# A change to a kernel

A Trainium2 kernel in raw Bass. Each change is traced through the code before it is run; then its result is given, and at the end why.

## The inputs

The reference program's inputs, by name, type and shape:

~~~text
L0_attn_hidden_states: float32 [4, 2048, 256]
L0_attn_in_proj_w: float32 [1024, 256]
L0_attn_conv_w: float32 [512, 4]
L0_attn_conv_b: float32 [512]
L0_attn_x_proj_w: float32 [96, 512]
L0_attn_dt_proj_w: float32 [512, 64]
L0_attn_dt_proj_b: float32 [512]
L0_attn_A_log: float32 [512, 16]
L0_attn_D_param: float32 [512]
L0_attn_out_proj_w: float32 [256, 512]
L0_ffn_wqkv: float32 [2, 256, 1536]
L0_ffn_q_scale: float32 [2, 64]
L0_ffn_k_scale: float32 [2, 64]
L0_ffn_wo: float32 [2, 512, 256]
L0_ffn_ln_g: float32 [2, 256]
L0_ffn_ln_b: float32 [2, 256]
L0_ffn_w1: float32 [2, 256, 1364]
L0_ffn_b1: float32 [2, 1364]
L0_ffn_w2: float32 [2, 682, 256]
L0_ffn_b2: float32 [2, 256]
L1_attn_Wq: float32 [256, 256]
L1_attn_bq: float32 [256]
L1_attn_Wk: float32 [256, 256]
L1_attn_bk: float32 [256]
L1_attn_Wv: float32 [256, 256]
L1_attn_bv: float32 [256]
L1_attn_gamma: float32 [256]
L1_attn_beta: float32 [256]
L1_ffn_gate_w: float32 [64, 256]
L1_ffn_gate_b: float32 [64]
L1_ffn_w1: float32 [64, 176, 256]
L1_ffn_w2: float32 [64, 256, 176]
L1_ffn_w3: float32 [64, 176, 256]
L1_ffn_ws1: float32 [352, 256]
L1_ffn_ws2: float32 [256, 352]
L1_ffn_ws3: float32 [352, 256]
~~~

## The kernel

This version passes the check below. Parts that the changes do not touch are left out, as marked.

~~~python
from contextlib import ExitStack
import numpy as np
import concourse.bass as bass
from concourse import mybir
from concourse.alu_op_type import AluOpType as ALU
F32 = mybir.dt.float32
BF16 = mybir.dt.bfloat16
I32 = mybir.dt.int32
ACT = mybir.ActivationFunctionType
AX = mybir.AxisListType
P = 128
B, L, D = 4, 2048, 256
T = B * L
NT = T // P
WPB = L // P
CH = 512
CT = CH // P
NC = T // CH
DH = D // P
# ... lines 20 to 23 left out
HID = int(D * 4 * 2 / 3)
NJ = -(-HID // P)
# ... lines 26 to 30 left out
SLOTS = 70
NS = 5
DI, NST, WC, R = 512, 16, 4, 64
Q = DI // P
CPB = L // CH
# ... lines 36 to 46 left out
BJ = -(-HID // NJ)
# ... lines 48 to 54 left out
def program(nc, A, out, book):
# ... lines 56 to 65 left out
    def rows(stage, slot, n, shift=0):
        at = (stage * SLOTS + slot) * P + shift
        return xs[at:at + n, :]
    with ExitStack() as top:
        def const(name, shape, dt=F32):
            return top.enter_context(nc.sbuf_tensor(name, shape, dt))
        ident = const("ident", [P, P])
# ... lines 73 to 77 left out
        with nc.cleanup_on_exit(), ExitStack() as ctx:
            mamba(nc, ctx, A, rows, x_in, ssm_out, ident, mhalf)
        for l in range(NL):
            with nc.cleanup_on_exit(), ExitStack() as ctx:
                attention(nc, ctx, A, rows, tabs, l, ident, identb, mhalf, xb_d)
            with nc.cleanup_on_exit(), ExitStack() as ctx:
                gated(nc, ctx, A, rows, l, ident, mhalf)
        with nc.cleanup_on_exit(), ExitStack() as ctx:
            route(nc, ctx, A, rows, x_in, ssm_out, xb_d, x1_d, xn1_d, y_d, kv_d, ident, mhalf, zrow)
        with nc.cleanup_on_exit(), ExitStack() as ctx:
            experts(nc, ctx, A, xb_d, y_d, ident)
        with nc.cleanup_on_exit(), ExitStack() as ctx:
            final(nc, ctx, A, x1_d, xn1_d, y_d, kv_d, out_rows, ident, mhalf)
def allocators(nc, ctx, tag=""):
    def sb(name, shape, dt=F32):
        return ctx.enter_context(nc.sbuf_tensor(name + tag, shape, dt))
    def ps(name, cols):
        return ctx.enter_context(nc.psum_tensor(name + tag, [P, cols], F32))
    def sem(name):
        return nc.alloc_semaphore(name + tag)
    return sb, ps, sem
def setup(nc, ctx, A, rows, tabs, ident, identb, mhalf, zrow):
    sb, ps, sem = allocators(nc, ctx)
# ... lines 101 to 104 left out
        sem(n) for n in ("id0", "zrow", "tab_load", "ltab", "zeros", "tabs"))
    s_id1 = sem("id1")
    with nc.Block() as block:
        @block.gpsimd
        def _(pool):
            pool.memset(zrow[:], 0.0).then_inc(s_zrow, 1)
            pool.memset(mhalf[:], -0.5)
            pool.memset(ident[:], 0.0)
            pool.memset(identb[:], 0.0).then_inc(s_id0, 1)
            pool.wait_ge(s_id0, 1)
            for m in (ident, identb):
# ... lines 116 to 118 left out
        def _(dve):
            dve.wait_ge(s_load, 16 * (1 + 6 * NL))
            for l in range(NL):
                dve.tensor_tensor(out=ltab[:, l], in0=base[:], in1=fac[:, l:l + 1, :].to_broadcast([P, WPB, 4 * DK]),
                                  op=ALU.mult).then_inc(s_ltab, 1)
        @block.sync
        def _(sp):
            sp.dma_start(base[:], A["c_rotary"].rearrange("w p c -> p w c")).then_inc(s_load, 16)
            for l in range(NL):
                for q, nm in enumerate(("L0_ffn_q_scale", "L0_ffn_k_scale")):
                    s = A[nm][l:l + 1, :]
                    o = 2 * q * DK
                    for dst, src in ((o, s), (o + DK, s[:, HK:DK]), (o + DK + HK, s[:, 0:HK])):
                        n = src.shape[1]
                        sp.dma_start(fac[:, l, dst:dst + n], src.to_broadcast([P, n])).then_inc(s_load, 16)
            sp.wait_ge(s_zrow, 1)
            for s in range(NS - 1):
                for b in range(B):
                    sp.dma_start(rows(s, tile_slot(b * WPB), 1, -1), zrow[0:1, :]).then_inc(s_zeros, 16)
            for l in range(NL):
                sp.wait_ge(s_ltab, l + 1)
                sp.dma_start(tabs[l * L:(l + 1) * L, :].rearrange("(w p) c -> p w c", p=P),
                             ltab[:, l]).then_inc(s_tabs, 16)
            sp.wait_ge(s_zeros, 16 * (NS - 1) * B)
# ... lines 143 to 158 stand in the diff
    xT = sb("mxT", [P, DH, CH])
# ... lines 160 to 200 stand in the diff
                ins.then_inc(done, 1)
            def in_x(f, q):
                if q < 2:
# ... lines 204 to 307 stand in the diff
        def _(act):
            def turn(f):
                act.wait_ge(s_tr, f + 1)
                for h in range(DH):
                    ins = act.activation(xT[:, h], p_f[h][:], ACT.Copy)
                ins.then_inc(s_xT, 1)
            def in_x(f, q):
                if q == 0:
                    act.wait_ge(s_carry, f + 1)
                act.wait_ge(s_inx, 4 * f + q + 1)
# ... lines 318 to 354 stand in the diff
                act.wait_ge(s_ea, f + 1)
                act.activation(ee[:], ee[:], ACT.Ln, bias=one[:]).then_inc(s_ln, 1)
            def front(f, n):
# ... lines 358 to 400 stand in the diff
                act.wait_ge(s_op, 2 * e + half + 1)
                act.activation(so[:, 2 * half:2 * half + 2].rearrange("p j d -> p (j d)"), p_f[half][:],
                               ACT.Copy).then_inc(s_so, 1)
# ... lines 404 to 423 stand in the diff
        def _(dve):
            def norm_a(c):
                dve.wait_ge(s_x, 16 * (c + 1))
                for j in range(CT):
                    ins = dve.bn_stats(nst[:, j], xin[:, j])
                ins.then_inc(s_nst, 1)
                dve.wait_ge(s_nst, c + 1)
                for j in range(CT):
                    ins = dve.bn_aggr(nmv[:, j], nst[:, j])
                ins.then_inc(s_nmv, 1)
                dve.wait_ge(s_nmv, c + 1)
                dve.tensor_scalar(nrs[:], nmv[:, :, 1], 1e-5, None, ALU.add).then_inc(s_nva, 1)
            def norm_b(c):
                dve.wait_ge(s_nrs, c + 1)
                for j in range(CT):
                    ins = dve.tensor_scalar(xin[:, j], xin[:, j], nmv[:, j, 0:1], nrs[:, j:j + 1], ALU.subtract,
                                            ALU.mult)
                ins.then_inc(s_nrm, 1)
# ... lines 442 to 577 stand in the diff
                if c > 0:
                    sp.wait_ge(s_tr, c)
                    sp.wait_ge(s_sxn, 16 * c)
                sp.dma_start(xin[:], tiles(x_in[c * CH:(c + 1) * CH, :])).then_inc(s_x, 16)
            def store_xn(c):
                sp.wait_ge(s_nrm, c + 1)
                sp.dma_start(tiles(rows(0, chunk_slot(c), CH)), xin[:]).then_inc(s_sxn, 16)
# ... lines 585 to 618 stand in the diff
    wo = sb("wo", [P, INNER // P, D])
    hx = [sb(f"hx{k}", [P, D]) for k in range(2)]
    tab = [sb(f"tab{k}", [P, 4, DK]) for k in range(2)]
    msk = [sb(f"msk{k}", [P, 2 * P], BF16) for k in range(2)]
    res = [sb(f"res{k}", [P, D]) for k in range(2)]
    xo = [sb(f"xo{k}", [P, D]) for k in range(2)]
    hT = sb("hT", [P, DH, P])
    sq = sb("sq", [P, 2 * INNER])
    n2 = [sb(f"n2{k}", [P, 2 * H]) for k in range(2)]
    rn = [sb(f"rn{k}", [P, 2 * H]) for k in range(2)]
# ... lines 629 to 637 left out
    p_qk, p_v, p_s, p_t, p_o = (ps(n, w) for n, w in (
# ... lines 639 to 642 left out
    s_w, s_none, s_zeros, s_zeroed = (sem(n) for n in ("a_weights", "a_none", "a_zeros", "a_zeroed"))
# ... lines 644 to 659 left out
    with nc.Block() as block:
        @block.tensor
        def _(pe):
            def turn_in(f):
# ... lines 664 to 666 left out
                for c in range(DH):
                    ins = pe.transpose(p_v[:, c * P:(c + 1) * P], hx[f % 2][:, c * P:(c + 1) * P], ident[:])
# ... lines 669 to 691 left out
            def scores(t, half):
# ... lines 693 to 706 left out
                for a in range(2):
                    for w, there in enumerate((qkT[(t - 1) % RING], here)):
                        for g in range(2):
                            c = (2 * half + a) * P
                            at = ((2 * g + a) * 2 + w) * P
# ... lines 712 to 745 left out
            def project(t):
                pe.wait_ge(s_oTe, t + 1)
                for c in range(INNER // P):
                    ins = pe.matmul(p_o[:, 0:D], oT[:, c * P:(c + 1) * P], wo[:, c, :], start=(c == 0),
                                    stop=(c == INNER // P - 1))
                ins.then_inc(s_wo, 1)
# ... lines 752 to 778 left out
        def _(act):
            def turn_out(t):
# ... lines 781 to 783 left out
                act.activation(oT[:], p_o[:], ACT.Copy).then_inc(s_oTe, 1)
            def turn_in(f):
# ... lines 786 to 788 left out
                act.activation(hT[:].rearrange("p c t -> p (c t)"), p_v[:, 0:D], ACT.Copy).then_inc(s_hTe, 1)
# ... lines 790 to 803 left out
            def turn_prob(t, half):
# ... lines 805 to 809 left out
                act.activation(tf[:, 0:INNER], p_t[:, 0:INNER], ACT.Copy).then_inc(s_pa[half], 1)
            def turn_qk(f):
# ... lines 812 to 814 left out
                act.activation(qkT[f % RING][:], p_qk[:], ACT.Copy).then_inc(s_qkTe, 1)
# ... lines 816 to 820 left out
            def values(f):
# ... lines 822 to 824 left out
                act.activation(vv[f % RING][:], p_v[:], ACT.Copy).then_inc(s_ve, 1)
# ... lines 826 to 852 left out
        def _(dve):
            def divide(t):
# ... lines 855 to 860 left out
                dve.tensor_tensor(out=o_sb[:].rearrange("p (h c) -> p h c", h=H),
                                  in0=p_o[:].rearrange("p (h c) -> p h c", h=H),
                                  in1=rden[:].unsqueeze(2).to_broadcast([P, H, DK]), op=ALU.mult).then_inc(s_o, 1)
# ... lines 864 to 876 left out
            def residual(t):
# ... lines 878 to 881 left out
                dve.tensor_tensor(out=xo[t % 2][:], in0=p_o[:, 0:D], in1=res[t % 2][:], op=ALU.add).then_inc(s_xo, 1)
# ... lines 883 to 889 left out
            def rotate(f):
# ... lines 891 to 907 left out
                dve.tensor_reduce(n2[k][:], sq[:].rearrange("p (h c) -> p h c", c=DK), AX.X, ALU.add).then_inc(s_n2, 1)
# ... lines 909 to 946 left out
        def _(sp):
            def load_tile(f):
# ... lines 949 to 955 left out
                at = (l * WPB + f % WPB) * P
# ... lines 957 to 985 left out
def gated(nc, ctx, A, rows, l, ident, mhalf):
    sb, ps, sem = allocators(nc, ctx, f"_{l}")
    w1 = sb("w1", [P, DH, 2 * HID])
    w2 = sb("w2", [BJ, NJ, D])
    b1 = sb("b1", [BJ, 2, NJ])
    b2 = sb("b2", [P, D])
# ... lines 992 to 995 left out
    st, mv, rstd = sb("gst", [P, CT, 6]), sb("gmv", [P, CT, 2]), sb("grstd", [P, CT])
# ... lines 997 to 1001 left out
    s_w = sem("g_weights")
    s_h, s_r, s_out = ([sem(f"g_{n}{k}") for k in range(2)] for n in ("h", "r", "out"))
    s_tr, s_w1, s_w2, s_gelu = (sem("g_" + n) for n in ("tr", "w1", "w2", "gelu"))
    s_st, s_mv, s_var, s_rs, s_norm, s_hT, s_hid, s_y, s_rb = (
        sem("g_" + n) for n in ("st", "mv", "var", "rs", "norm", "hT", "hid", "y", "rb"))
    with nc.Block() as block:
        @block.sync
        def _(sp):
# ... lines 1010 to 1017 left out
            for j in range(NJ):
                n = BLK[j]
                sp.dma_start(w2[0:n, j, :], A["L0_ffn_w2"][l, j * BJ:j * BJ + n, :]).then_inc(s_w, 16)
                for q in range(2):
                    at = q * HID + j * BJ
# ... lines 1023 to 1092 left out
        def _(dve):
# ... lines 1094 to 1119 left out
            def gate(c, j):
                n, k = BLK[j], j % 2
                if j == 0 and c > 0:
                    dve.wait_ge(s_w2, 2 * c)
                dve.wait_ge(s_gelu, NJ * c + j + 1)
                dve.scalar_tensor_tensor(out=hid[0:n, j], in0=p_a[k][0:n, :], scalar=b1[0:n, 0, j:j + 1],
                                         in1=gg[k][0:n, :], op0=ALU.add, op1=ALU.mult).then_inc(s_hid, 1)
# ... lines 1127 to 1161 left out
def route(nc, ctx, A, rows, x_in, ssm_out, xb_d, x1_d, xn1_d, y_d, kv_d, ident, mhalf, zrow):
    sb, ps, sem = allocators(nc, ctx)
    x, s0, f0 = sb("rx", [P, CT, D]), sb("rs0", [P, CT, D]), sb("rf0", [P, CT, D])
    st, mv, rs = sb("rst", [P, CT, 6]), sb("rmv", [P, CT, 2]), sb("rrs", [P, CT])
    xe = [sb(f"xe{k}", [P, CT, EXT]) for k in range(2)]
    xT = sb("rxT", [P, DH, CH])
# ... lines 1168 to 1171 left out
    cs = sb("rcs", [P, CT, 2, D])
# ... lines 1173 to 1199 left out
    p_h = [ps(f"rp_h{k}", CH) for k in range(2)]
    lg = p_l[:, 0:CT * NE].rearrange("p (j e) -> p j e", j=CT)
    s_w, s_x, s_cs, s_sx1, s_sz, s_kvo, s_y0 = (
        sem("r_" + n) for n in ("weights", "x", "cs", "sx1", "sz", "kvo", "y0"))
    s_sxn, s_disp = ([sem(f"r_{n}{k}") for k in range(2)] for n in ("sxn", "disp"))
    s_tr, s_kp, s_ksum, s_kvsum, s_lg, s_pos, s_sp, s_z = (
        sem("r_" + n) for n in ("tr", "kp", "ksum", "kvsum", "lg", "pos", "sp", "z"))
    s_sf, s_xT, s_kg, s_vg, s_lex, s_sg, s_zs = (sem("r_" + n) for n in ("sf", "xT", "kg", "vg", "lex", "sg", "zs"))
    s_sm, s_x1, s_st, s_mv, s_va, s_ln, s_ka, s_krs, s_kvst, s_lmx, s_lsub = (
        sem("r_" + n) for n in ("sm", "x1", "st", "mv", "va", "ln", "ka", "krs", "kvst", "lmx", "lsub"))
    s_lsum, s_lrec, s_sc, s_sb, s_m8, s_m6, s_mr, s_mkf, s_mb, s_ms, s_ma = (
        sem("r_" + n) for n in ("lsum", "lrec", "sc", "sb", "m8", "m6", "mr", "mkf", "mb", "ms", "ma"))
    s_sl, s_sw, s_s8, s_so, s_idx, s_tk, s_tw, s_sh = (
# ... lines 1213 to 1571 left out
def experts(nc, ctx, A, xb_d, y_d, ident):
    sb, ps, sem = allocators(nc, ctx)
    EB, U, AHEAD = EI // 2, 8, 4
# ... lines 1575 to 1577 left out
    xT = [sb(f"exT{k}", [P, DH, P]) for k in range(2)]
# ... lines 1579 to 1583 left out
    s_x, s_w, s_add = ([sem(f"e_{n}{k}") for k in range(U)] for n in ("x", "w", "add"))
    s_tr, s_up, s_dn, s_xT, s_sg, s_far, s_idx, s_hd, s_yb = (
# ... lines 1586 to 1682 left out
def final(nc, ctx, A, x1_d, xn1_d, y_d, kv_d, out_rows, ident, mhalf):
    sb, ps, sem = allocators(nc, ctx)
    xn, x1, ym = ([sb(f"{n}{k}", [P, CT, D]) for k in range(CPB)] for n in ("fxn", "fx1", "fym"))
    cs = [sb(f"fcs{k}", [P, CT, 2, D]) for k in range(2)]
    kv = sb("fkv", [P, 2 * D])
    xT = sb("fxT", [P, DH, CH])
# ... lines 1689 to 1698 left out
    st, mv, rs = sb("fst", [P, CT, 6]), sb("fmv", [P, CT, 2]), sb("frs", [P, CT])
    p_tr, p_q, p_t2, p_o = (ps(n, CT * D) for n in ("fp_tr", "fp_q", "fp_t2", "fp_o"))
    s_w, s_kv, s_ones = (sem("f_" + n) for n in ("weights", "kv", "ones"))
    s_xn, s_x1, s_ym = ([sem(f"f_{n}{k}") for k in range(CPB)] for n in ("xn", "x1", "ym"))
    s_cs, s_out = ([sem(f"f_{n}{k}") for k in range(2)] for n in ("cs", "out"))
    s_tr, s_qp, s_t2, s_o, s_xT, s_qg, s_qrT, s_sy = (
        sem("f_" + n) for n in ("tr", "qp", "t2", "o", "xT", "qg", "qrT", "sy"))
    s_qa, s_qrs, s_zz, s_ze, s_rz, s_os, s_re, s_st, s_mv, s_va, s_ln, s_ga, s_be, s_sy1 = (
        sem("f_" + n) for n in ("qa", "qrs", "zz", "ze", "rz", "os", "re", "st", "mv", "va", "ln", "ga", "be", "sy1"))
    s_qr, s_zt, s_rs, s_fin = (sem("f_" + n) for n in ("qr", "zt", "rs", "fin"))
    with nc.Block() as block:
# ... lines 1710 to 1742 left out
        def _(pe):
            def queries(f):
# ... lines 1745 to 1755 left out
                for j in range(CT):
                    dst = p_q[:, j * D:(j + 1) * D]
# ... lines 1758 to 1901 left out
    half = np.arange(0, DK, 2, dtype=np.float32)
# ... lines 1903 to 1907 left out
    scale = base[None, :] ** ((t - L // 2) / np.float32(P // 2)).astype(np.float32)[:, None]
    scale = np.concatenate([scale, scale], axis=-1)
# ... lines 1910 to 1917 left out
    sel = np.broadcast_to((np.arange(96)[:, None] % 32 == np.arange(32)[None, :])[:, :, None], (96, 32, P))
# ... lines 1919 to 1936 left out
        A = {k: nc.dram_tensor(f"in_{k}", v.shape, mybir.dt.from_np(v.dtype), kind="ExternalInput").ap()
             for k, v in arrays.items()}
# ... lines 1939 to 1942 left out
~~~

## The check

Each version is built for the chip and then run in the instruction-level simulator with its race detector on. The run must end, and the outputs must be finite and agree with the reference within bounds. A version can fail by a data race, a semaphore race, a deadlock, NaN or inf, wrong values, a read of memory that it has not written, or a refusal by the build. The simulator fills memory that was never written with NaN and refuses most reads of bytes that still belong to an earlier tile.

## Change 1, to the kernel above

~~~diff
--- before.py
+++ after.py
@@ -143,16 +143,20 @@
             sp.wait_ge(s_tabs, 16 * NL)
 def mamba(nc, ctx, A, rows, x_in, ssm_out, ident, mhalf):
     sb, ps, sem = allocators(nc, ctx)
-    NB, LAG = 4, 2
+    NG, BANKS, STEPS = 4, 4, Q * 4
+    TILES = STEPS * 4
+    dl_d = nc.dram_tensor("delta_rows", [2, DI, CH], F32).ap()
+    du_d = nc.dram_tensor("drive_rows", [2, DI, CH], F32).ap()
+    bc_d = nc.dram_tensor("bc_rows", [2, 2 * NST, CH], F32).ap()
     w_in = sb("w_in", [P, DH, 2 * DI])
     w_xp = sb("w_xp", [P, Q, R + 2 * NST])
-    w_bc = sb("w_bc", [P, Q, 3, 2 * NST])
     w_dt = sb("w_dt", [R, DI])
     w_out = sb("w_out", [P, Q, D])
     cw = sb("cw", [P, Q, WC])
     cb, dtb, dpar = (sb(n, [P, Q]) for n in ("cb", "dtb", "dpar"))
-    am = sb("am", [P, Q, NST])
-    sel = sb("sel", [96, 2 * NST, P], BF16)
+    am = sb("am", [P, Q, 4, NG])
+    skipw = sb("skipw", [P, Q, P])
+    fold = sb("fold", [P, 32])
     one = sb("one", [P, 1])
     xin = sb("xin", [P, CT, D])
     nst, nmv, nrs = sb("nst", [P, CT, 6]), sb("nmv", [P, CT, 2]), sb("nrs", [P, CT])
@@ -160,41 +164,43 @@
     xr = sb("xr", [P, Q, WC - 1 + CH])
     cv = sb("cv", [P, Q, CH])
     xd = sb("xd", [R, CH])
-    bc, bcr = sb("bc", [96, CH]), sb("bcr", [96, CH])
-    bct = sb("bct", [96, CH], BF16)
-    bc3 = [sb(f"bc3{k}", [96, CH], BF16) for k in range(2)]
-    ee = sb("ee", [P, Q, CH])
-    uu, sz, dl, du, da = ([sb(f"{n}{k}", [P, Q, CH]) for k in range(2)] for n in ("uu", "sz", "dl", "du", "da"))
-    hh = [sb(f"hh{k}", [P, Q, CH]) for k in range(NB)]
-    cs = [sb(f"cs{k}", [P, CH]) for k in range(NB)]
-    hlast = sb("hlast", [P, NST, Q])
+    bcs = sb("bcs", [96, CH])
+    ee, dl, du = (sb(n, [P, Q, CH]) for n in ("ee", "dl", "du"))
+    uu, sz = ([sb(f"{n}{k}", [P, Q, CH]) for k in range(2)] for n in ("uu", "sz"))
+    brep, crep = ([sb(f"{n}{k}", [P, NG, CH]) for k in range(2)] for n in ("brep", "crep"))
+    dlrep, durep = ([sb(f"{n}{k}", [P, 4, CH]) for k in range(2)] for n in ("dlrep", "durep"))
+    db, hh = ([sb(f"{n}{k}", [P, 4, CH]) for k in range(2)] for n in ("db", "hh"))
+    hlast = sb("hlast", [P, TILES])
     so = sb("so", [P, CT, D])
-    p_acc = ps("p_acc", Q * CH)
-    p_b, p_c = ps("p_b", CH), ps("p_c", CH)
+    p_h = ps("p_h", BANKS * CH)
+    p_acc, p_cv = ps("p_acc", CH), ps("p_cv", CH)
     p_f = [ps(f"p_f{k}", CH) for k in range(2)]
-    s_w, s_x, s_sxn, s_st = (sem(n) for n in ("m_weights", "m_x", "m_sxn", "m_st"))
-    s_one, s_aexp, s_nst, s_nmv, s_nva, s_nrs, s_nrm = (
-        sem("m_" + n) for n in ("one", "aexp", "nst", "nmv", "nva", "nrs", "nrm"))
-    s_aneg = sem("m_aneg")
-    s_tr, s_inx, s_inz, s_xp, s_bc, s_dt, s_bn, s_cn, s_ac, s_op = (
-        sem("m_" + n) for n in ("tr", "inx", "inz", "xp", "bc", "dt", "bn", "cn", "ac", "op"))
-    s_xT, s_xr, s_zr, s_u, s_xd, s_bcs, s_rl, s_ea, s_ln, s_sz, s_ex, s_ce, s_so = (
-        sem("m_" + n) for n in ("xT", "xr", "zr", "u", "xd", "bcs", "rl", "ea", "ln", "sz", "ex", "ce", "so"))
-    s_carry, s_tap, s_b1, s_r1, s_b2, s_r2, s_b3c, s_sp, s_du, s_db, s_sc, s_yu = (
-        sem("m_" + n) for n in ("carry", "tap", "b1", "r1", "b2", "r2", "b3c", "sp", "du", "db", "sc", "yu"))
-    s_hl, s_hc, s_yz = (sem("m_" + n) for n in ("hl", "hc", "yz"))
+    s_w, s_x, s_sxn, s_st, s_dw, s_bw = (sem("m_" + n) for n in ("weights", "x", "sxn", "st", "dw", "bw"))
+    s_rep, s_bcr = ([sem(f"m_{n}{k}") for k in range(2)] for n in ("rep", "bcr"))
+    s_one, s_aexp, s_aneg, s_skipw, s_fold = (sem("m_" + n) for n in ("one", "aexp", "aneg", "skipw", "fold"))
+    s_nst, s_nmv, s_nva, s_nrs, s_nrm = (sem("m_" + n) for n in ("nst", "nmv", "nva", "nrs", "nrm"))
+    s_tr, s_inx, s_inz, s_xp, s_dt, s_ac, s_op = (sem("m_" + n) for n in ("tr", "inx", "inz", "xp", "dt", "ac", "op"))
+    s_xT, s_xr, s_zr, s_u, s_sz, s_xd, s_rl, s_ea, s_ln, s_hl, s_ex, s_so = (
+        sem("m_" + n) for n in ("xT", "xr", "zr", "u", "sz", "xd", "rl", "ea", "ln", "hl", "ex", "so"))
+    s_carry, s_tap, s_cv, s_sc, s_hc, s_yz = (sem("m_" + n) for n in ("carry", "tap", "cv", "sc", "hc", "yz"))
+    s_sp, s_du, s_db = (sem("m_" + n) for n in ("sp", "du", "db"))
+    def kept(i):
+        b, at = i // (CPB * TILES), i % (CPB * TILES)
+        return b * (CPB - 1) * TILES + at + 1
     with nc.Block() as block:
         @block.tensor
         def _(pe):
             def turn(f):
+                if f > 0:
+                    pe.wait_ge(s_rl, 4 * f)
+                if f > 2:
+                    pe.wait_ge(s_so, 2 * (f - 2))
                 pe.wait_ge(s_nrm, f + 1)
-                if f > 0:
-                    pe.wait_ge(s_zr, 4 * f)
                 for h in range(DH):
                     for j in range(CT):
                         ins = pe.transpose(p_f[h][:, j * P:(j + 1) * P], xin[:, j, h * P:(h + 1) * P], ident[:])
                 ins.then_inc(s_tr, 1)
-            def project(f, q, o, done):
+            def project(q, o, done):
                 for h in range(DH):
                     ins = pe.matmul(p_f[q % 2][:], w_in[:, h, o + q * P:o + (q + 1) * P], xT[:, h], start=(h == 0),
                                     stop=(h == DH - 1))
@@ -204,104 +210,78 @@
                     pe.wait_ge(s_xT, f + 1)
                 else:
                     pe.wait_ge(s_xr, 4 * f + q - 1)
-                project(f, q, 0, s_inx)
+                project(q, 0, s_inx)
             def in_z(f, q):
                 if q < 2:
                     pe.wait_ge(s_xr, 4 * f + q + 3)
-                    if f > 1:
-                        pe.wait_ge(s_so, 2 * (f - 2) + q + 1)
                 else:
-                    pe.wait_ge(s_rl, 4 * f + q + 1)
-                project(f, q, DI, s_inz)
+                    pe.wait_ge(s_zr, 4 * f + q - 1)
+                project(q, DI, s_inz)
             def x_proj(f, k):
-                pe.wait_ge(s_zr, 4 * f + 2)
+                if f > 1:
+                    pe.wait_ge(s_so, 2 * (f - 2) + 2)
                 pe.wait_ge(s_u, f + 1)
                 for q in range(Q):
-                    ins = pe.matmul(p_f[0][0:R, :], w_xp[:, q, 0:R], uu[k][:, q], start=(q == 0), stop=(q == Q - 1))
+                    ins = pe.matmul(p_f[0][0:96, :], w_xp[:, q, :], uu[k][:, q], start=(q == 0), stop=(q == Q - 1))
                 ins.then_inc(s_xp, 1)
-            def bc_proj(f, k):
-                for q in range(Q):
-                    ins = pe.matmul(p_f[1][0:96, :], w_bc[:, q].rearrange("p r n -> p (r n)"), uu[k][:, q],
-                                    start=(q == 0), stop=(q == Q - 1))
-                ins.then_inc(s_bc, 1)
             def dt_proj(f, q):
-                if q == 0:
-                    pe.wait_ge(s_xd, f + 1)
-                elif q == 1:
-                    pe.wait_ge(s_bcs, f + 1)
-                else:
+                pe.wait_ge(s_xd, f + 1)
+                if q >= 2:
                     pe.wait_ge(s_rl, 4 * f + q - 1)
-                pe.matmul(p_f[q % 2][:], w_dt[:, q * P:(q + 1) * P], xd[:], start=True, stop=True).then_inc(s_dt, 1)
+                pe.matmul(p_f[(q + 1) % 2][:], w_dt[:, q * P:(q + 1) * P], xd[:], start=True, stop=True).then_inc(s_dt, 1)
             def front(f, n):
                 k = f % 2
                 if n == 0:
                     turn(f)
-                elif n in (1, 2):
-                    in_x(f, 2 * n - 2)
-                    in_x(f, 2 * n - 1)
-                elif n == 5:
+                    in_x(f, 0)
+                    in_x(f, 1)
+                elif n == 1:
+                    in_x(f, 2)
+                    in_x(f, 3)
                     in_z(f, 0)
                     in_z(f, 1)
+                elif n == 2:
+                    in_z(f, 2)
+                    in_z(f, 3)
+                elif n == 7:
+                    x_proj(f, k)
                 elif n == 8:
-                    x_proj(f, k)
-                elif n == 9:
-                    bc_proj(f, k)
-                elif n in (10, 11):
-                    dt_proj(f, 2 * n - 20)
-                    dt_proj(f, 2 * n - 19)
-                elif n in (12, 13):
-                    in_z(f, n - 10)
-            def cast(c, n):
-                g = c * NST + n
-                if n == 0:
-                    pe.wait_ge(s_b3c, c + 1)
-                if g > 0:
-                    pe.wait_ge(s_db, g)
-                pe.matmul(p_b[:], sel[:, n, :], bc3[c % 2][:], start=True, stop=True).then_inc(s_bn, 1)
-                if g > 0:
-                    pe.wait_ge(s_ce, g)
-                pe.matmul(p_c[:], sel[:, NST + n, :], bc3[c % 2][:], start=True, stop=True).then_inc(s_cn, 1)
-            def add_state(c, n):
-                g = c * NST + n
-                if n == 0 and c > 0:
-                    pe.wait_ge(s_yu, c)
-                pe.wait_ge(s_hc, g + 1)
-                for q in range(Q):
-                    ins = pe.matmul(p_acc[:, q * CH:(q + 1) * CH], ident[:], hh[g % NB][:, q], start=(n == 0),
-                                    stop=(n == NST - 1), skip_group_check=True)
+                    for q in range(Q):
+                        dt_proj(f, q)
+            def add_states(c, q, g):
+                s = (c * Q + q) * NG + g
+                if g == 0:
+                    if s > 0:
+                        pe.wait_ge(s_yz, c * Q + q)
+                    pe.matmul(p_acc[:], skipw[:, q], uu[c % 2][:, q], start=True, stop=False, skip_group_check=True)
+                pe.wait_ge(s_hc, 4 * s + 4)
+                for j in range(4):
+                    ins = pe.matmul(p_acc[32 * j:32 * j + 32, :], fold[:], hh[s % 2][:, j], start=False,
+                                    stop=(g == NG - 1), skip_group_check=True)
                 ins.then_inc(s_ac, 1)
             def out_proj(e, half):
-                k = e % 2
-                pe.wait_ge(s_yz, e + 1)
+                pe.wait_ge(s_yz, 4 * e + 4)
                 if e + 2 < NC:
-                    pe.wait_ge(s_xr, 4 * (e + 2) + 4)
-                else:
-                    pe.wait_ge(s_zr, 4 * NC)
-                if e + 1 == NC:
+                    pe.wait_ge(s_zr, 4 * (e + 2) + 4)
+                elif e + 1 == NC:
                     pe.wait_ge(s_so, 2 * e)
                 for j in (2 * half, 2 * half + 1):
                     for q in range(Q):
-                        ins = pe.matmul(p_f[half][:, (j % 2) * D:(j % 2 + 1) * D], uu[k][:, q, j * P:(j + 1) * P],
+                        ins = pe.matmul(p_f[half][:, (j % 2) * D:(j % 2 + 1) * D], uu[e % 2][:, q, j * P:(j + 1) * P],
                                         w_out[:, q, :], start=(q == 0), stop=(q == Q - 1))
                 ins.then_inc(s_op, 1)
             pe.wait_ge(s_w, 16 * WLOADS)
-            for n in range(NST):
+            for n in range(STEPS):
                 front(0, n)
+            pe.wait_ge(s_skipw, 1)
+            pe.wait_ge(s_fold, 1)
             for c in range(NC):
-                cast(c, 0)
-                for n in range(NST):
-                    if n + 1 < NST:
-                        cast(c, n + 1)
-                    if n >= LAG:
-                        add_state(c, n - LAG)
-                    elif c > 0:
-                        add_state(c - 1, n - LAG + NST)
-                    if n in (3, 4) and c > 0:
-                        out_proj(c - 1, n - 3)
+                for n in range(STEPS):
                     if c + 1 < NC:
                         front(c + 1, n)
-            for n in range(NST - LAG, NST):
-                add_state(NC - 1, n)
+                    if n in (4, 5) and c > 0:
+                        out_proj(c - 1, n - 4)
+                    add_states(c, n // NG, n % NG)
             out_proj(NC - 1, 0)
             out_proj(NC - 1, 1)
         @block.scalar
@@ -318,37 +298,32 @@
                 act.activation(xr[:, q, WC - 1:], p_f[q % 2][:], ACT.Copy).then_inc(s_xr, 1)
             def in_z(f, q, k):
                 if q == 0 and f > 1:
-                    act.wait_ge(s_yz, f - 1)
+                    act.wait_ge(s_yz, 4 * (f - 1))
                 act.wait_ge(s_inz, 4 * f + q + 1)
                 act.activation(sz[k][:, q], p_f[q % 2][:], ACT.Copy).then_inc(s_zr, 1)
-            def silu_u(f, k):
+            def silus(f, k):
                 if f > 1:
                     act.wait_ge(s_op, 2 * (f - 1))
-                act.wait_ge(s_tap, 4 * f + 4)
+                act.wait_ge(s_cv, 4 * f + 4)
                 for q in range(Q):
                     ins = act.activation(uu[k][:, q], cv[:, q], ACT.Silu, bias=cb[:, q:q + 1])
                 ins.then_inc(s_u, 1)
-            def silu_z(f, k):
                 act.wait_ge(s_zr, 4 * f + 4)
                 act.activation(sz[k][:], sz[k][:], ACT.Silu).then_inc(s_sz, 1)
             def x_proj(f):
                 if f > 0:
                     act.wait_ge(s_dt, 4 * f)
+                    act.wait_ge(s_bw, 16 * f)
                 act.wait_ge(s_xp, f + 1)
-                act.activation(xd[:], p_f[0][0:R, :], ACT.Copy).then_inc(s_xd, 1)
-            def bc_proj(f):
-                if f > 0:
-                    act.wait_ge(s_b3c, f)
-                act.wait_ge(s_bc, f + 1)
-                act.activation(bc[:], p_f[1][0:96, :], ACT.Copy).then_inc(s_bcs, 1)
-            def dt_proj(f, q, k):
+                act.activation(xd[:], p_f[0][0:R, :], ACT.Copy)
+                act.activation(bcs[R:96, :], p_f[0][R:96, :], ACT.Copy).then_inc(s_xd, 1)
+            def dt_proj(f, q):
                 if q == 0 and f > 0:
-                    act.wait_ge(s_sp, f)
-                if q == 0 and f > 1:
-                    act.wait_ge(s_ex, NST * (f - 1))
+                    act.wait_ge(s_du, 4 * f)
+                    act.wait_ge(s_dw, 16 * 8 * f)
                 act.wait_ge(s_dt, 4 * f + q + 1)
-                act.activation(ee[:, q], p_f[q % 2][:], ACT.Abs, bias=dtb[:, q:q + 1])
-                act.activation(dl[k][:, q], p_f[q % 2][:], ACT.Relu, bias=dtb[:, q:q + 1]).then_inc(s_rl, 1)
+                act.activation(ee[:, q], p_f[(q + 1) % 2][:], ACT.Abs, bias=dtb[:, q:q + 1])
+                act.activation(dl[:, q], p_f[(q + 1) % 2][:], ACT.Relu, bias=dtb[:, q:q + 1]).then_inc(s_rl, 1)
             def softplus(f):
                 act.wait_ge(s_rl, 4 * f + 4)
                 act.activation(ee[:], ee[:], ACT.Exp, scale=-1.0).then_inc(s_ea, 1)
@@ -358,43 +333,41 @@
                 k = f % 2
                 if n == 0:
                     turn(f)
-                elif n in (1, 2):
-                    in_x(f, 2 * n - 2)
-                    in_x(f, 2 * n - 1)
-                elif n == 5:
+                    in_x(f, 0)
+                    in_x(f, 1)
+                elif n == 1:
+                    in_x(f, 2)
+                    in_x(f, 3)
                     in_z(f, 0, k)
                     in_z(f, 1, k)
+                elif n == 2:
+                    in_z(f, 2, k)
+                    in_z(f, 3, k)
+                elif n == 6:
+                    silus(f, k)
                 elif n == 7:
-                    silu_u(f, k)
+                    x_proj(f)
                 elif n == 8:
-                    x_proj(f)
+                    for q in range(Q):
+                        dt_proj(f, q)
                 elif n == 9:
-                    bc_proj(f)
-                elif n in (10, 11):
-                    dt_proj(f, 2 * n - 20, k)
-                    dt_proj(f, 2 * n - 19, k)
-                elif n == 12:
-                    in_z(f, 2, k)
                     softplus(f)
-                elif n == 13:
-                    in_z(f, 3, k)
-                elif n == 14:
-                    silu_z(f, k)
-            def decay(c, n):
-                g, k = c * NST + n, c % 2
-                if n == 0:
-                    act.wait_ge(s_sp, c + 1)
-                if g > 1:
-                    act.wait_ge(s_sc, g - 1)
-                for q in range(Q):
-                    ins = act.activation(da[g % 2][:, q], dl[k][:, q], ACT.Exp, scale=am[:, q, n:n + 1])
-                ins.then_inc(s_ex, 1)
-            def c_row(c, n):
-                g = c * NST + n
-                if g >= NB:
-                    act.wait_ge(s_hc, g - NB + 1)
-                act.wait_ge(s_cn, g + 1)
-                act.activation(cs[g % NB][:], p_c[:], ACT.Copy).then_inc(s_ce, 1)
+            def save_last(i):
+                act.wait_ge(s_hc, i + 1)
+                if i // TILES % CPB != CPB - 1:
+                    at = (i % BANKS + 1) * CH - 1
+                    act.activation(hlast[:, i % TILES:i % TILES + 1], p_h[:, at:at + 1], ACT.Copy).then_inc(s_hl, 1)
+                    act.wait_ge(s_hl, kept(i))
+            def decay(c, q, g):
+                use = c * Q + q
+                if g == 0:
+                    act.wait_ge(s_rep[use % 2], 128 * (use // 2 + 1))
+                for j in range(4):
+                    i = (use * NG + g) * 4 + j
+                    if i >= BANKS:
+                        save_last(i - BANKS)
+                    act.activation(p_h[:, (i % BANKS) * CH:(i % BANKS + 1) * CH], dlrep[use % 2][:, j], ACT.Exp,
+                                   scale=am[:, q, j, g:g + 1]).then_inc(s_ex, 1)
             def out_proj(e, half):
                 if half == 0 and e > 0:
                     act.wait_ge(s_st, 16 * e)
@@ -404,20 +377,16 @@
             act.wait_ge(s_w, 16 * WLOADS)
             act.wait_ge(s_one, 1)
             act.activation(am[:], am[:], ACT.Exp).then_inc(s_aexp, 1)
-            for n in range(NST):
+            for n in range(STEPS):
                 front(0, n)
             act.wait_ge(s_aneg, 1)
             for c in range(NC):
-                decay(c, 0)
-                c_row(c, 0)
-                for n in range(NST):
-                    if n + 1 < NST:
-                        decay(c, n + 1)
-                        c_row(c, n + 1)
-                    if n in (3, 4) and c > 0:
-                        out_proj(c - 1, n - 3)
+                for n in range(STEPS):
+                    decay(c, n // NG, n % NG)
                     if c + 1 < NC:
                         front(c + 1, n)
+                    if n in (4, 5) and c > 0:
+                        out_proj(c - 1, n - 4)
             out_proj(NC - 1, 0)
             out_proj(NC - 1, 1)
         @block.vector
@@ -442,136 +411,125 @@
             def carry(f):
                 if f % CPB == 0:
                     if f > 0:
-                        dve.wait_ge(s_tap, 4 * f)
+                        dve.wait_ge(s_cv, 4 * f)
                     dve.memset(xr[:, :, 0:WC - 1], 0.0).then_inc(s_carry, 1)
                 else:
-                    dve.wait_ge(s_tap, 4 * f)
+                    dve.wait_ge(s_cv, 4 * f)
                     dve.tensor_copy(xr[:, :, 0:WC - 1], xr[:, :, CH:CH + WC - 1]).then_inc(s_carry, 1)
-            def tap(f, i):
-                if i == 0:
-                    if f > 0:
-                        dve.wait_ge(s_u, f)
-                    dve.wait_ge(s_xr, 4 * f + 4)
-                else:
-                    dve.wait_ge(s_tap, 4 * f + i)
-                for q in range(Q):
-                    if i == 0:
-                        ins = dve.tensor_scalar(cv[:, q], xr[:, q, 0:CH], cw[:, q, 0:1], None, ALU.mult)
-                    else:
-                        ins = dve.scalar_tensor_tensor(out=cv[:, q], in0=xr[:, q, i:i + CH], scalar=cw[:, q, i:i + 1],
-                                                       in1=cv[:, q], op0=ALU.mult, op1=ALU.add)
-                ins.then_inc(s_tap, 1)
-            def split(f, k):
-                dve.wait_ge(s_bcs, f + 1)
-                dve.tensor_copy(bct[:], bc[:]).then_inc(s_b1, 1)
-                if f > 1:
-                    dve.wait_ge(s_cn, NST * (f - 1))
-                dve.tensor_copy(bc3[k][0:32, :], bc[0:32, :])
-                dve.wait_ge(s_b1, f + 1)
-                dve.tensor_tensor(out=bcr[:], in0=bc[:], in1=bct[:], op=ALU.subtract).then_inc(s_r1, 1)
-                dve.wait_ge(s_r1, f + 1)
-                dve.tensor_copy(bct[:], bcr[:]).then_inc(s_b2, 1)
-                dve.tensor_copy(bc3[k][32:64, :], bcr[32:64, :])
-                dve.wait_ge(s_b2, f + 1)
-                dve.tensor_tensor(out=bcr[64:96, :], in0=bcr[64:96, :], in1=bct[64:96, :],
-                                  op=ALU.subtract).then_inc(s_r2, 1)
-                dve.wait_ge(s_r2, f + 1)
-                dve.tensor_copy(bc3[k][64:96, :], bcr[64:96, :]).then_inc(s_b3c, 1)
-            def delta_u(f, k):
-                dve.wait_ge(s_ln, f + 1)
-                dve.tensor_tensor(out=dl[k][:], in0=dl[k][:], in1=ee[:], op=ALU.add).then_inc(s_sp, 1)
-                dve.wait_ge(s_sp, f + 1)
-                dve.tensor_tensor(out=du[k][:], in0=dl[k][:], in1=uu[k][:], op=ALU.mult).then_inc(s_du, 1)
+            def convolve(f, q):
+                m = 3 * (4 * f + q)
+                if q == 0 and f > 0:
+                    dve.wait_ge(s_u, f)
+                if 4 * f + q > 0:
+                    dve.wait_ge(s_cv, 4 * f + q)
+                dve.wait_ge(s_xr, 4 * f + q + 1)
+                dve.tensor_scalar(p_cv[:], xr[:, q, 0:CH], cw[:, q, 0:1], None, ALU.mult).then_inc(s_tap, 1)
+                for i in (1, 2):
+                    dve.wait_ge(s_tap, m + i)
+                    dve.scalar_tensor_tensor(out=p_cv[:], in0=xr[:, q, i:i + CH], scalar=cw[:, q, i:i + 1], in1=p_cv[:],
+                                             op0=ALU.mult, op1=ALU.add).then_inc(s_tap, 1)
+                dve.wait_ge(s_tap, m + 3)
+                dve.scalar_tensor_tensor(out=cv[:, q], in0=xr[:, q, 3:3 + CH], scalar=cw[:, q, 3:4], in1=p_cv[:],
+                                         op0=ALU.mult, op1=ALU.add).then_inc(s_cv, 1)
             def front(f, n):
-                k = f % 2
-                if n == 1:
-                    carry(f)
-                elif n in (3, 4, 5, 6):
-                    tap(f, n - 3)
-                elif n == 9:
-                    split(f, k)
-                elif n == 13:
-                    delta_u(f, k)
-            def drive(c, n):
-                g = c * NST + n
-                if n == 0:
-                    dve.wait_ge(s_du, c + 1)
-                if g >= NB:
-                    dve.wait_ge(s_ac, g - NB + 1)
-                dve.wait_ge(s_bn, g + 1)
-                dve.tensor_tensor(out=hh[g % NB][:], in0=du[c % 2][:],
-                                  in1=p_b[:].unsqueeze(1).to_broadcast([P, Q, CH]), op=ALU.mult).then_inc(s_db, 1)
-            def scan(c, n):
-                g, first = c * NST + n, c % CPB == 0
+                if n in (2, 3, 4, 5):
+                    convolve(f, n - 2)
+                if n == 5 and f + 1 < NC:
+                    carry(f + 1)
+            def scan(i):
+                c, s, j = i // TILES, i // 4, i % 4
+                first = c % CPB == 0
+                bank = p_h[:, (i % BANKS) * CH:(i % BANKS + 1) * CH]
+                if j == 0:
+                    dve.wait_ge(s_db, s + 1)
                 if not first:
-                    dve.wait_ge(s_hl, g - NST + 1)
-                dve.wait_ge(s_ex, g + 1)
-                dve.wait_ge(s_db, g + 1)
-                for q in range(Q):
-                    ins = dve.tensor_tensor_scan(out=hh[g % NB][:, q], data0=da[g % 2][:, q], data1=hh[g % NB][:, q],
-                                                 initial=0.0 if first else hlast[:, n, q:q + 1],
-                                                 op0=ALU.mult, op1=ALU.add)
-                ins.then_inc(s_sc, 1)
-            def skip(e):
-                k = e % 2
-                dve.wait_ge(s_ac, NST * (e + 1))
-                for q in range(Q):
-                    ins = dve.scalar_tensor_tensor(out=uu[k][:, q], in0=uu[k][:, q], scalar=dpar[:, q:q + 1],
-                                                   in1=p_acc[:, q * CH:(q + 1) * CH], op0=ALU.mult, op1=ALU.add)
-                ins.then_inc(s_yu, 1)
+                    dve.wait_ge(s_hl, kept(i - TILES))
+                dve.wait_ge(s_ex, i + 1)
+                dve.tensor_tensor_scan(out=bank, data0=bank, data1=db[s % 2][:, j],
+                                       initial=0.0 if first else hlast[:, i % TILES:i % TILES + 1], op0=ALU.mult,
+                                       op1=ALU.add).then_inc(s_sc, 1)
+            def weigh(i):
+                c, s, j = i // TILES, i // 4, i % 4
+                if s % STEPS == 0 and j == 0:
+                    dve.wait_ge(s_bcr[c % 2], 128 * (c // 2 + 1))
+                if j == 0 and s > 1:
+                    dve.wait_ge(s_ac, s - 1)
+                dve.wait_ge(s_sc, i + 1)
+                dve.tensor_tensor(out=hh[s % 2][:, j], in0=p_h[:, (i % BANKS) * CH:(i % BANKS + 1) * CH],
+                                  in1=crep[c % 2][:, s % NG], op=ALU.mult).then_inc(s_hc, 1)
+            def gate(c, q):
+                dve.wait_ge(s_sz, c + 1)
+                dve.wait_ge(s_ac, (c * Q + q + 1) * NG)
+                dve.tensor_tensor(out=uu[c % 2][:, q], in0=p_acc[:], in1=sz[c % 2][:, q], op=ALU.mult).then_inc(s_yz, 1)
             dve.memset(one[:], 1.0).then_inc(s_one, 1)
             dve.wait_ge(s_w, 16 * WLOADS)
+            dve.tensor_reduce(fold[:], ident[:].rearrange("p (a m) -> p m a", a=4), AX.X, ALU.add).then_inc(s_fold, 1)
+            for q in range(Q):
+                ins = dve.tensor_scalar(skipw[:, q], ident[:], dpar[:, q:q + 1], None, ALU.mult)
+            ins.then_inc(s_skipw, 1)
             dve.wait_ge(s_aexp, 1)
             dve.tensor_scalar(am[:], am[:], -1.0, None, ALU.mult).then_inc(s_aneg, 1)
+            carry(0)
             norm_a(0)
             norm_b(0)
-            for n in range(NST):
+            for n in range(STEPS):
                 front(0, n)
             norm_a(1)
             norm_b(1)
+            scan(0)
             for c in range(NC):
-                drive(c, 0)
-                for n in range(NST):
-                    if n + 1 < NST:
-                        drive(c, n + 1)
-                    scan(c, n)
-                    if n == LAG - 1 and c > 0:
-                        skip(c - 1)
+                for n in range(STEPS):
+                    for j in range(4):
+                        i = (c * STEPS + n) * 4 + j
+                        if i + 1 < NC * TILES:
+                            scan(i + 1)
+                        weigh(i)
+                        use = c * Q + n // NG
+                        if n % NG == 0 and j == 1 and use > 0:
+                            gate((use - 1) // Q, (use - 1) % Q)
                     if c + 1 < NC:
                         front(c + 1, n)
-                    if n == 7 and c + 2 < NC:
+                    if n == 8 and c + 2 < NC:
                         norm_a(c + 2)
-                    if n == 10 and c + 2 < NC:
+                    if n == 11 and c + 2 < NC:
                         norm_b(c + 2)
-            skip(NC - 1)
+            gate(NC - 1, Q - 1)
         @block.gpsimd
         def _(pool):
             def rstd(c):
                 pool.wait_ge(s_nva, c + 1)
                 pool.tensor_tensor(out=nrs[:], in0=nrs[:], in1=mhalf[:, 0:CT], op=ALU.pow).then_inc(s_nrs, 1)
-            def weigh(c, n):
-                g = c * NST + n
-                b = g % NB
-                pool.wait_ge(s_sc, g + 1)
-                pool.tensor_copy(hlast[:, n].unsqueeze(2), hh[b][:, :, CH - 1:CH]).then_inc(s_hl, 1)
-                pool.wait_ge(s_ce, g + 1)
-                pool.wait_ge(s_hl, g + 1)
-                pool.tensor_tensor(out=hh[b][:], in0=hh[b][:], in1=cs[b][:].unsqueeze(1).to_broadcast([P, Q, CH]),
-                                   op=ALU.mult).then_inc(s_hc, 1)
-            def gate(e):
-                k = e % 2
-                pool.wait_ge(s_yu, e + 1)
-                pool.tensor_tensor(out=uu[k][:], in0=uu[k][:], in1=sz[k][:], op=ALU.mult).then_inc(s_yz, 1)
+            def delta(f, q):
+                k, m = f % 2, 4 * f + q
+                pool.wait_ge(s_ln, f + 1)
+                pool.tensor_tensor(out=dl[:, q], in0=dl[:, q], in1=ee[:, q], op=ALU.add).then_inc(s_sp, 1)
+                if f > 0 and q == 0:
+                    pool.wait_ge(s_dw, 128 * f)
+                pool.wait_ge(s_sp, m + 1)
+                pool.tensor_tensor(out=du[:, q], in0=dl[:, q], in1=uu[k][:, q], op=ALU.mult).then_inc(s_du, 1)
+            def drive(c, q, g):
+                use = c * Q + q
+                s = use * NG + g
+                if g == 0:
+                    pool.wait_ge(s_rep[use % 2], 128 * (use // 2 + 1))
+                if g == 0 and q == 0:
+                    pool.wait_ge(s_bcr[c % 2], 128 * (c // 2 + 1))
+                if s > 1:
+                    pool.wait_ge(s_sc, 4 * (s - 1))
+                pool.tensor_tensor(out=db[s % 2][:], in0=durep[use % 2][:],
+                                   in1=brep[c % 2][:, g:g + 1, :].to_broadcast([P, 4, CH]),
+                                   op=ALU.mult).then_inc(s_db, 1)
             rstd(0)
+            for q in range(Q):
+                delta(0, q)
             rstd(1)
             for c in range(NC):
-                for n in range(NST):
-                    weigh(c, n)
-                    if n == LAG - 1 and c > 0:
-                        gate(c - 1)
-                    if n == 7 and c + 2 < NC:
+                for n in range(STEPS):
+                    drive(c, n // NG, n % NG)
+                    if n in (9, 10, 11, 12) and c + 1 < NC:
+                        delta(c + 1, n - 9)
+                    if n == 8 and c + 2 < NC:
                         rstd(c + 2)
-            gate(NC - 1)
         @block.sync
         def _(sp):
             def load_x(c):
@@ -585,34 +543,72 @@
             def store_out(e):
                 sp.wait_ge(s_so, 2 * e + 2)
                 sp.dma_start(tiles(ssm_out[(e + 1) * CH:(e + 2) * CH, :]), so[:]).then_inc(s_st, 16)
+            def spread_bc(f):
+                k = f % 2
+                sp.wait_ge(s_xd, f + 1)
+                sp.dma_start(bc_d[k], bcs[R:96, :]).then_inc(s_bw, 16)
+                if f > 1:
+                    sp.wait_ge(s_db, STEPS * (f - 1))
+                    sp.wait_ge(s_hc, TILES * (f - 1))
+                sp.wait_ge(s_bw, 16 * (f + 1))
+                for a in range(4):
+                    for o, dst in ((0, brep[k]), (NST, crep[k])):
+                        sp.dma_start(dst[32 * a:32 * a + 32].rearrange("p g t -> p (g t)"),
+                                     bc_d[k, o + 4 * a:o + 4 * a + 4, :].rearrange("g t -> (g t)").unsqueeze(0)
+                                     .to_broadcast([32, NG * CH])).then_inc(s_bcr[k], 16)
+            def store_delta(f, q):
+                sp.wait_ge(s_du, 4 * f + q + 1)
+                sp.dma_start(dl_d[f % 2, q * P:(q + 1) * P, :], dl[:, q]).then_inc(s_dw, 16)
+                sp.dma_start(du_d[f % 2, q * P:(q + 1) * P, :], du[:, q]).then_inc(s_dw, 16)
+            def spread_delta(c, q):
+                use = c * Q + q
+                if use > 1:
+                    sp.wait_ge(s_ex, 16 * (use - 1))
+                    sp.wait_ge(s_db, NG * (use - 1))
+                sp.wait_ge(s_dw, 128 * (c + 1))
+                for a in range(4):
+                    for dst, src in ((dlrep, dl_d), (durep, du_d)):
+                        sp.dma_start(dst[use % 2][32 * a:32 * a + 32], src[c % 2, q * P:(q + 1) * P, :].rearrange(
+                            "(j p) t -> p j t", p=32)).then_inc(s_rep[use % 2], 16)
             sp.dma_start(w_in[:], A["L0_attn_in_proj_w"].rearrange("(c p) n -> p c n", p=P)).then_inc(s_w, 16)
             sp.dma_start(w_xp[:], A["L0_attn_x_proj_w"].rearrange("(q p) n -> p q n", p=P)).then_inc(s_w, 16)
-            for r in range(3):
-                sp.dma_start(w_bc[:, :, r, :],
-                             A["L0_attn_x_proj_w"][:, R:].rearrange("(q p) n -> p q n", p=P)).then_inc(s_w, 16)
             sp.dma_start(w_dt[:], A["L0_attn_dt_proj_w"]).then_inc(s_w, 16)
             sp.dma_start(w_out[:], A["L0_attn_out_proj_w"].rearrange("(q p) n -> p q n", p=P)).then_inc(s_w, 16)
             sp.dma_start(cw[:], A["L0_attn_conv_w"].rearrange("(q p) n -> p q n", p=P)).then_inc(s_w, 16)
             for dst, nm in ((cb, "L0_attn_conv_b"), (dtb, "L0_attn_dt_proj_b"), (dpar, "L0_attn_D_param")):
                 for q in range(Q):
                     sp.dma_start(dst[:, q:q + 1], A[nm].unsqueeze(1)[q * P:(q + 1) * P, :]).then_inc(s_w, 16)
-            sp.dma_start(am[:], A["L0_attn_A_log"].rearrange("(q p) n -> p q n", p=P)).then_inc(s_w, 16)
-            sp.dma_start(sel[:], A["c_select"]).then_inc(s_w, 16)
+            for a in range(4):
+                sp.dma_start(am[32 * a:32 * a + 32].rearrange("p q j g -> p (q j) g"),
+                             A["L0_attn_A_log"][:, 4 * a:4 * a + 4].rearrange("(r p) g -> p r g", p=32)).then_inc(s_w, 16)
             load_x(0)
             store_xn(0)
             load_x(1)
+            spread_bc(0)
+            for q in range(Q):
+                store_delta(0, q)
+            spread_delta(0, 0)
             store_xn(1)
             for c in range(NC):
+                spread_delta(c, 1)
                 if c + 2 < NC:
                     load_x(c + 2)
+                spread_delta(c, 2)
                 if c > 0:
                     store_out(c - 1)
-                if c + 2 < NC:
-                    store_xn(c + 2)
+                if c + 1 < NC:
+                    spread_bc(c + 1)
+                spread_delta(c, 3)
+                if c + 1 < NC:
+                    for q in range(Q):
+                        store_delta(c + 1, q)
+                        if q == 1 and c + 2 < NC:
+                            store_xn(c + 2)
+                    spread_delta(c + 1, 0)
             store_out(NC - 1)
             sp.wait_ge(s_sxn, 16 * NC)
             sp.wait_ge(s_st, 16 * NC)
-WLOADS = 22
+WLOADS = 21
 def attention(nc, ctx, A, rows, tabs, l, ident, identb, mhalf, xb_d):
     sb, ps, sem = allocators(nc, ctx, f"_{l}")
     wqkv = sb("wqkv", [P, DH, 3 * INNER])
~~~

### Trace

1. Hunks in order.
   - Buffers: `w_bc`, `sel`, `bc*` and `cs` go. `skipw`, `fold`, `bcs`, `brep/crep`, `dlrep/durep`, `db` and two-slot `hh` come, with three DRAM scratch tensors. PSUM becomes `p_h` (4 banks), `p_acc`, `p_cv`, `p_f` (2).
   - PE: `add_states` folds 32-partition blocks into `p_acc`; x_proj and bc_proj merge.
   - ACT: `decay` writes exponentials into `p_h`; `save_last` writes `hlast`.
   - DVE: `convolve` through `p_cv`; `scan(i+1)` then `weigh(i)`; `gate`; `norm_a` at n == 8, `norm_b` at n == 11.
   - Pool: `delta`, `drive`, `rstd` at n == 8.
   - SP: `spread_bc`, `store_delta`, `spread_delta`. `WLOADS` 22 to 21.
   - Constants: STEPS = 16, TILES = 64, NC = 16.

2. Does the space fit? Bytes per partition: weights 8192+1536+2048+4096; small tensors and `am` 372; `skipw` 2048; `fold` 128; `xin` and norm 4240; `xT` 4096; `xr` 8240; `cv` 8192; `xd` and `bcs` 4096; `ee/dl/du` 24576; `uu/sz` 32768; the replicated sets 65536; `db/hh` 32768; `hlast` 256; `so` 4096. The total is 207284. About 208 KiB is usable, so about 5,500 remain for the outer constants. `ident` takes 512, and the rest are declared in left-out lines. The total cannot be completed from print, but nothing printed breaks it. PSUM is 4+1+1+2 = 8 banks, exactly full.

3. Is WLOADS right? w_in, w_xp, w_dt, w_out and cw make 5; three vectors times four make 12; `am` makes 4. The sum is 21.

4. Are the new operands legal? `tensor_tensor_scan` has one PSUM input (`bank`), with `db` in SBUF. `weigh`, `gate` and `convolve` likewise take one PSUM tensor each, within the one-PSUM-input rule on the Trainium skill's PSUM page. Pool touches only SBUF. `fold` outputs start at partitions 0, 32, 64 and 96, allowed column tiles. The skip matmul with `start=True` covers all four quadrants, so the later `start=False` writes add.

5. Is the layout consistent? `am[32a+p,q,j,g]` holds channel 128q+32j+p and state 4a+g. `dlrep[32a+p,j]` holds the same channel, and `brep` rows 4a+g the same state. `fold` sums p mod 32 into `p_acc[32j+m]`, which is that channel. The values agree.

6. Can a slot be overwritten early? Tile 4 reuses bank 0: `save_last(0)` waits `s_hc` 1, after `weigh(0)`. `hh` slot s%2: `s_ac >= s-1` covers state s-2. `db`: `s_sc >= 4(s-1)` covers s-2. `dlrep` at use 2 waits `s_ex` 16 and `s_db` 4, so use 0 is finished on both readers. Middle trip `kept(70)` = 71; the scan of tile 134 asks for it.

7. Are the shared DMA counts met by the intended increments? `s_dw` gains 128 per chunk, and Pool waits 128f before writing `du` for f, so the next batch starts only after the previous one. `s_rep` next use on a slot follows both consumers. `bc_d[k]` is rewritten after `s_xd` f+1, behind ACT's decays of chunk f-2, which needed DVE's wait on `s_bcr`. Ordered.

8. Does start-up move? DVE does carry(0), norm 0, conv 0, carry(1), then norm_a(1) and norm_b(1); `s_nva` becomes 2. Pool does rstd(0), four deltas, rstd(1), then `drive(0,0,0)`, giving `s_db` = 1. SP has spread use 0. `scan(0)` waits `s_db` 1 and `s_ex` 1. It starts.

9. Do the first steps move? At n = 0, DVE runs i = 0..3, issuing scans 1..4. `scan(4)` has s = 1, j = 0 and waits `s_db` 2, from Pool's n = 1, where Pool's only wait is step 6's (`s > 1`). For n = 1, `scan(8)` waits `s_db` 3 from n = 2, after `s_sc` 4. So DVE at the end of step n always needs Pool's drive n+1. That is harmless while Pool does nothing DVE-dependent after drive n that comes later in DVE's order.

10. Is there such a Pool wait? In c = 0, n = 8, Pool's order is `drive(c, n // NG, n % NG)`, giving `s_db` = 9, then
    `if n == 8 and c + 2 < NC: rstd(c + 2)`, whose first line is `pool.wait_ge(s_nva, c + 1)`, called with 2: it waits `s_nva >= 3`. Drive n = 9, which brings `s_db` to 10, stands behind it in the same stream.

11. Who raises `s_nva` to 3? Only `norm_a(2)`, in DVE's `if n == 8 and c + 2 < NC: norm_a(c + 2)`, placed after the whole `for j in range(4)` loop and `front`. Within that loop at n = 8, j = 3, i = 35, the code calls `scan(36)` first. There s = 9 and j = 0, so `dve.wait_ge(s_db, s + 1)` asks for 10.

12. Does anything else increment `s_db`? Only `drive` does, once per call; after steps 0..8 the count is 9. Does anything else increment `s_nva`? Only `norm_a`; the count is 2. Pool waits for DVE's norm_a(2), while DVE waits for Pool's drive 9. Each wait stands ahead of the instruction that would release the other, independent of timing. The cycle closes.

13. Can the other streams reach this point, or stop earlier? The front work for f = 1 up to n = 7 needs `s_nrm` 2 and `s_carry` 2 (both given), `s_cv` 8 by n = 5, and `silus` at n = 6 ahead of `x_proj` at n = 7. SP issues use 2 before `spread_bc(1)`, so decay n = 8 has its data. ACT's dt_proj(1) at n = 8 needs `s_du` 4 and `s_dw` 128, both given before the loop. Nothing stops earlier.

14. Remaining places, briefly. The `p_f` handover holds: dt_proj uses `(q + 1) % 2`, and `turn` waits `s_rl` 4f plus `s_so`. `bcs` is read by DMA before reuse through `s_bw`. No race was found ahead of the stop.

15. Weighing. The Pool/DVE cycle on `s_nva` 3 against `s_db` 10 in chunk 0, step 8, is certain on every schedule and comes before any output is complete. The only competitor is the unseen constant sizes, for which no fault is shown. The forecast is a hang.

Verdict before the run: it deadlocks (chance of passing: 3 in 100).

### Result

The version deadlocked.

~~~text
DeadlockException: Deadlock detected!
simulate(): machine quiescent with 55 timeline(s) still parked — deadlock:
  core 0 I-13756: parked on SemWait { wait: SyncWait { sync_type: semaphore, id: 117, ant_name: Some("m_nva"), wait_mode: sem_ge_imm, wait_value: Some(3), wait_reg: None }, receive_overhead_ns: 35 }
  core 0 I-14717: parked on SemWait { wait: SyncWait { sync_type: semaphore, id: 146, ant_name: Some("m_du"), wait_mode: sem_ge_imm, wait_value: Some(5), wait_reg: None }, receive_overhead_ns: 0 }
  core 0 I-282: parked on SemWait { wait: SyncWait { sync_type: semaphore, id: 143, ant_name: Some("m_hc"), wait_mode: sem_ge_imm, wait_value: Some(36), wait_reg: None }, receive_overhead_ns: 29 }
[cut]
~~~

## Trying a fix

Steps 10 to 12 found this cycle: the `m_nva` wait for 3 is `rstd(2)` on Pool, ahead of the tenth `drive`. The `m_du` wait for 5 is SP's `store_delta(1, 0)`, behind it. The `m_hc` 36 wait awaits `weigh(35)`. The list is cut. `rstd` must follow drive 9.

~~~diff
--- before.py
+++ after.py
@@ -529,5 +529,5 @@
                     if n in (9, 10, 11, 12) and c + 1 < NC:
                         delta(c + 1, n - 9)
-                    if n == 8 and c + 2 < NC:
+                    if n == 9 and c + 2 < NC:
                         rstd(c + 2)
         @block.sync
~~~

Drive 9 now precedes `rstd(2)`, so `scan(36)` gets `s_db` 10 and DVE reaches `norm_a(2)`. The `delta(1, 0)` ahead of `rstd` needs only `s_ln` 2, which ACT gives after `weigh(35)`; `norm_b(2)` waits later, at n == 11. Counts, space and slots are unchanged. The remaining risk is a fault in later chunks or in the values, which the stop hid; recounting the waits of chunks 1 and 15 shows none. Chance of passing: 86 in 100.

The patched version passed the check.

The run confirms in the simulator that issuing `drive` n = 9 before `rstd` breaks the cycle; the patched version was not run on a chip. It cures the fault: one call moves by one step, no wait is added, and the change stays whole. It gives up one step of slack between `rstd` and `norm_b` at n == 11. The printed code shows no second cycle of this kind. The try is wrong that `delta(1, 0)` needs only `s_ln` 2: it also waits for `s_dw` 128, which SP's stores of chunk 0 give before SP's loop over the chunks, and for `s_sp` 5, which its own first instruction gives. The pass does not prove the values for other inputs.

## Why change 1 failed

The deciding rule comes from the code: one engine's waits stand in its program order, so a wait also holds back every later instruction of that engine. The Trainium skill's PSUM page calls VectorE and GpSimdE queues strict FIFO, so a chip would hang too (not run).

Before the change `drive` ran on DVE itself. In chunk 0 at n = 7, its look-ahead `drive(0, 8)` waited for `s_ac` 5, which needs Pool only up to `weigh(0, 4)`, well ahead of `rstd`.

The trace in hindsight. The forecast of a hang was right. Steps 10 to 12 decided it, and both their counts were recounted and are correct. Step 9 is false where it says "Pool's only wait is step 6's (`s > 1`)" at n = 1: there s = 1 and g = 1, so `drive` waits on nothing. Step 2 left the space sum open because outer constants are left out; the build reached simulation and the patched version passed, which settles it. Step 13's claim that nothing stops earlier fits the parked waits at `m_hc` 36 and `m_du` 5. Step 14's claim of no race in the `p_f` handover is supported, for the simulator, by the patched version, whose patch leaves those lines alone.

To carry over. Where two engines wait on each other, find for each wait the exact place in the other engine's program order where its increment is issued, look-ahead calls included. If a wait ahead of that increment needs an increment that stands behind the first wait, and nothing else supplies either count, the two deadlock.
